# A change to a kernel

A Trainium2 kernel in raw Bass. Each change is traced through the code before it is run; then its result is given, and at the end why.

## The inputs

From the reference program:

~~~python
kernel_name = 'mk_vit_tower_cls_d1_tok_img768_r4_0d3323'
~~~

The reference program's inputs, by name, type and shape:

~~~text
x: float32 [16, 128, 128, 3]
cls_tok: float32 [1, 1, 192]
L0_tok_W: float32 [768, 192]
L0_tok_b: float32 [192]
L0_attn_w_qkv: float32 [192, 768]
L0_attn_temp: float32 [12, 1]
L0_attn_w_out: float32 [768, 192]
L0_attn_b_out: float32 [192]
L0_ffn_ln1_g: float32 [192]
L0_ffn_ln1_b: float32 [192]
L0_ffn_W1: float32 [768, 192]
L0_ffn_b1: float32 [768]
L0_ffn_ln2_g: float32 [768]
L0_ffn_ln2_b: float32 [768]
L0_ffn_W2: float32 [192, 768]
L0_ffn_b2: float32 [192]
L0_ffn_sparsity: float32 []
~~~

## The kernel

This version passes the check below. Parts that the changes do not touch are left out, as marked.

~~~python
from contextlib import ExitStack
import numpy as np
import concourse.bass as bass
from concourse import mybir
from concourse.alu_op_type import AluOpType as ALU
ACT = mybir.ActivationFunctionType
AX = mybir.AxisListType
F32 = mybir.dt.float32
BF16 = mybir.dt.bfloat16
I32 = mybir.dt.int32
F16 = mybir.dt.float16
U16 = mybir.dt.uint16
P = 128
BATCH = 16
PATCHES = 64
SEQ = PATCHES + 1
D = 192
HALF = D // 2
HID = 768
C = HID // P
HEADS = 12
IPT = P // PATCHES
TILES = BATCH // IPT
EPS = 1e-5
N_W = HID * D
WCOLS = N_W // P
HI_ROUNDS = 15
LO_ROUNDS = 16
ROUNDS = HI_ROUNDS + LO_ROUNDS
FOLD = SEQ // 2
BIG = 3.0e38
LIFT = 2.0 ** 127
ROUND_MAGIC = 1.5 * 2.0 ** 23
MCH = WCOLS // P
ONES_CH = 2
# ... lines 36 to 42 stand in the diff
def head_row(h):
    c = h // 2
    return 32 * (c % 4) + 2 * (c // 4) + h % 2
def vit_block(nc, x_t, cls_tok, tok_w, rows3, w_qkv, temp_cols, w_out, ln1_gb, w1_flat, w1_t, b1,
              ln2_gb, w2_t, sparsity, head_cols, rows_ident, out):
    ctx = ExitStack()
    with ctx:
# ... lines 50 to 53 left out
        def sem(name):
            return ctx.enter_context(nc.semaphore(name))
# ... lines 56 to 59 left out
        wqkv_sb = sb("wqkv_sb", [HALF, 2, HID])
        wout_sb = sb("wout_sb", [P, C, D])
        temp_sb = sb("temp_sb", [P, C, 32])
        ln1gb_sb = sb("ln1gb_sb", [HALF, 2, 2])
# ... lines 64 to 77 left out
        hT_all = sb("hT_all", [HALF, 2, TILES * P + 1])
# ... lines 79 to 107 left out
        yT = sb("yT", [HALF + 1, 2, 2, P + BATCH])
        w1q = sb("w1q", [HALF + 1, 2, HID])
        w1t_sb = sb("w1t_sb", [HALF, 2, HID])
        w1neg = sb("w1neg", [HALF, 2, HID])
        gb1_s = sb("gb1_s", [HALF, 2, 2])
        gb2_s = sb("gb2_s", [P, 2, C])
# ... lines 114 to 117 left out
        bet_b = sb("bet_b", [P, C, P])
# ... lines 119 to 130 left out
        absw = sb("absw", [P, 2, WCOLS])
        hi16 = sb("hi16", [P, 2, WCOLS], U16)
        lo16 = sb("lo16", [P, 2, WCOLS], U16)
        wide = sb("wide", [P, 2, WCOLS])
        cmask = sb("cmask", [P, 2, WCOLS], BF16)
# ... lines 136 to 147 left out
        sel = sb("sel", [P, 12, 2])
# ... lines 149 to 156 left out
        cnt_all = ps_c[:, 4:6]
# ... lines 158 to 166 left out
        ffn_in = sem("ffn_in")
# ... lines 168 to 209 left out
        yn_turned = sem("yn_turned")
        yT_ready = sem("yT_ready")
        crow_in_h1 = sem("crow_in_h1")
        hid_done = sem("hid_done")
# ... lines 214 to 226 left out
        part_copied = sem("part_copied")
        count_done = sem("count_done")
        base_ready = sem("base_ready")
# ... lines 230 to 236 stand in the diff
        tern_step = sem("tern_step")
        scale_ready = sem("scale_ready")
        gb_ready = sem("gb_ready")
        w2g_ready = sem("w2g_ready")
        bet_ready = sem("bet_ready")
# ... lines 242 to 244 left out
        N_FFN = 4
        CLS = TILES
        JOBS = [(t, 0, P) for t in range(TILES)]
        JOBS.insert(CLS_WITH + 1, (CLS, P, BATCH))
        NJ = len(JOBS)
        starts = [EARLY + TILES + sum(map(len, ATTN_PLAN[:i])) for i in range(len(ATTN_PLAN))]
        rounds_of = {i: {place: starts[i] + k for k, place in enumerate(places)}
                     for i, places in enumerate(ATTN_PLAN)}
        block = ctx.enter_context(nc.Block())
        def job(i):
            t, col, n = JOBS[i]
            return t, CLS_WITH if t == CLS else t, col, n, h1c[:] if t == CLS else h1[:, t, :]
        def last_job(t):
            return t + 2 if t >= CLS_WITH else t + 1
        def width(t):
            return P + BATCH if t == CLS_WITH else P
        def stores_before(i, j):
            return sum(1 if t == CLS else IPT for t, _, _ in JOBS[i:j:2])
        @block.sync
        def _(sp):
# ... lines 265 to 274 left out
            sp.dma_start(w1t_sb[:], w1_t).then_inc(ffn_in, 16)
            sp.dma_start(w1q[HALF:HALF + 1, 1, :], b1).then_inc(ffn_in, 16)
            sp.dma_start(ln1gb_sb[:], ln1_gb).then_inc(ffn_in, 16)
            sp.dma_start(ln2gb_sb[:], ln2_gb).then_inc(ffn_in, 16)
# ... lines 279 to 292 left out
        def ffn_turn_bank(j):
            return ps_c if j % 2 == 0 else ps_l
# ... lines 295 to 301 left out
        def _(pe):
# ... lines 303 to 319 left out
            def embed(t, ks):
                if ks[0] == 0:
                    if t == 0:
                        pe.wait_ge(tokw_in, 16)
                    if t >= 3:
                        pe.wait_ge(h0_ready, t - 2)
                    pe.wait_ge(x_in[t], 16)
                dst = embed_bank(t)[:, 0:D]
                for k in ks:
                    last = nc.tensor.matmul(dst, x_sb[:, t, k, :], tokw_sb[:, k, :],
                                            start=(k == 0), stop=(k == C - 1))
                if ks[-1] == C - 1:
                    last.then_inc(tok_done, 1)
# ... lines 333 to 341 left out
            def project(t, cs):
                if cs[0] == 0:
                    pe.wait_ge(hT_ready, t + 2)
                    if t == 0:
                        pe.wait_ge(wqkv_in, 16)
                    else:
                        pe.wait_ge(w_copied, t)
                n = P + 1 if t == 0 else P
                at = t * P + (t > 0)
                for c in cs:
                    for k in range(2):
                        last = nc.tensor.matmul(ps_w[:, c // 3, (c % 3) * n:(c % 3 + 1) * n],
                                                wqkv_sb[:, k, c * P:(c + 1) * P], hT_all[:, k, at:at + n],
                                                start=(k == 0), stop=(k == 1))
                if cs[-1] == C - 1:
                    last.then_inc(w_done, 1)
# ... lines 358 to 371 left out
            def spread(t, cs):
                if cs[0] == 0:
                    pe.wait_ge(pi_ready, t + 1)
                    if t == 0:
                        pe.wait_ge(h0_ready, TILES)
                        pe.wait_ge(hT_ready, TILES + 1)
                    else:
                        pe.wait_ge(inv_sum_ready, t)
                for c in cs:
                    last = nc.tensor.matmul(ps_b[:, c // 3, (c % 3) * 2 * (SEQ + 1):(c % 3 + 1) * 2 * (SEQ + 1)],
                                            hrows_sb[:, c, :], pi[:, :, :].rearrange("h b n -> h (b n)"),
                                            start=True, stop=True)
                if cs[-1] == C - 1:
                    last.then_inc(spread_done, 1)
            def combine(t, cs):
                if cs[0] == 0:
                    pe.wait_ge(oT_ready, t + 1)
                    if t == 0:
                        pe.wait_ge(attn_in, 16 * N_ATTN)
                    if t >= 1:
                        pe.wait_ge(h1_ready, t)
                for c in cs:
                    last = nc.tensor.matmul(ps_o[:, 0:D], oT[:, t % 2, c, :], wout_sb[:, c, :],
                                            start=(c == 0), stop=(c == C - 1))
                if cs[-1] == C - 1:
                    last.then_inc(out_done, 1)
# ... lines 398 to 404 left out
            def beta_row():
                pe.wait_ge(tern_step, 4)
                pe.wait_ge(bet_ready, 1)
# ... lines 408 to 415 left out
            def turn_yn(t):
                pe.wait_ge(yn_ready, t + 1)
                if t == 0:
                    pe.wait_ge(gb_ready, 2)
                if t == 1:
                    pe.wait_ge(exp_done, 2 * TILES)
                if t >= 2:
                    pe.wait_ge(yT_ready, 2 * (t - 1))
                if t == CLS_WITH:
                    pe.wait_ge(ync_ready, 1)
                bank = ffn_turn_bank(t)
                for k in range(2):
                    at = 128 + k * width(t)
                    last = nc.tensor.transpose(bank[0:HALF, at:at + P], yn[:, t % 2, k * HALF:(k + 1) * HALF], ident)
                    if t == CLS_WITH:
                        last = nc.tensor.transpose(bank[0:HALF, at + P:at + P + BATCH],
                                                   ync[:, k * HALF:(k + 1) * HALF], ident[0:BATCH, 0:BATCH])
                last.then_inc(yn_turned, 1)
            def hidden(t):
                n = width(t)
                pe.wait_ge(yT_ready, 2 * (t + 1))
                if t == 0:
                    pe.wait_ge(tern_step, 2)
# ... lines 439 to 443 left out
                for c in range(C):
                    for k in range(2):
                        last = nc.tensor.matmul(hidden_bank(t)[:, c // 3, (c % 3) * n:(c % 3 + 1) * n],
                                                w1q[0:HALF + k, k, c * P:(c + 1) * P], yT[0:HALF + k, t % 2, k, 0:n],
                                                start=(k == 0), stop=(k == 1))
                last.then_inc(hid_done, 1)
            def contract(i):
                _, ht, at, n, _ = job(i)
# ... lines 452 to 459 left out
                for c in range(C):
                    nc.tensor.matmul(dst[0:n, 0:D + 1], gl[:, ht % 2, c, at:at + n], w2g[:, c, :],
                                     start=(c == 0), stop=(c == C - 1))
                pe.wait_ge(gsum_ready, ht + 1)
                nc.tensor.matmul(dst[0:n, D + 1:D + 2], gsum[:, ht % 2, at:at + n], ones[:, 0:1],
                                 start=True, stop=True).then_inc(ffn_done, 1)
            pe.wait_ge(ones_set, 4)
            embed(0, range(C))
            for r in range(EARLY):
                count(r)
                embed(1, range(3 * r, 3 * r + 3))
                total(r)
# ... lines 472 to 490 stand in the diff
            for s in range(TILES):
                rr = rounds_of.get(s, {})
                ahead = s + 1 < TILES
# ... lines 494 to 499 left out
                if 1 <= s < TILES - 1:
                    project(s + 1, range(1, 2))
                if 0 in rr:
                    total(rr[0])
                if ahead:
                    project(s + 1, range(2 if s > 0 else 4, 5))
                if 1 in rr:
                    count(rr[1])
                if ahead:
                    project(s + 1, range(5, C))
                if 1 in rr:
                    total(rr[1])
                if s >= 2:
                    combine(s - 2, range(0, 3))
# ... lines 514 to 526 stand in the diff
                    count(rr[3])
                if s >= 2:
                    combine(s - 2, range(4, 5))
                if 3 in rr:
                    total(rr[3])
                if s >= 2:
                    combine(s - 2, range(5, C))
                if ahead:
                    logits(s + 1)
                if s + 2 < TILES:
                    project(s + 2, range(0, 1))
            turn_yn(0)
            hidden(0)
            combine(TILES - 2, range(C))
# ... lines 541 to 544 left out
            combine(TILES - 1, range(C))
# ... lines 546 to 558 left out
        def _(act):
# ... lines 560 to 565 left out
            def signs_of(r):
# ... lines 567 to 570 left out
                with nc.allow_low_precision(reason="whole numbers up to WCOLS are exact in float16"):
                    nc.scalar.activation(signs[:], keys[:, 1, ONES_COLS:], ACT.Sign, bias=cand[:, 1:2], scale=-1.0,
                                         accum_out=part[:, 1:2])
            def copy_part(r):
                act.wait_ge(part_done, r + 1)
                nc.scalar.copy(part[:, 0:4:3], cnt_part).then_inc(part_copied, 1)
            def copy_hT(f):
                act.wait_ge(hn_turned, f + 1)
                src = turn_bank(f)[0:HALF, 0:2 * P].rearrange("p (k n) -> p k n", k=2)
                if f == 0:
                    nc.scalar.copy(hT_all[:, :, P:P + 1], src[:, :, 0:1]).then_inc(hT_ready, 1)
                else:
                    at = (f - 1) * P + (f > 1)
                    nc.scalar.copy(hT_all[:, :, at:at + P], src).then_inc(hT_ready, 1)
# ... lines 585 to 594 left out
            def square_w(t):
# ... lines 596 to 598 left out
                for src, at in w_parts(t):
                    last = nc.scalar.activation(at(wsq), src, ACT.Square)
                last.then_inc(wsq_ready, 1)
            def copy_w(t):
                if t >= 2:
                    act.wait_ge(wwp_ready, t - 1)
                for src, at in w_parts(t):
                    last = nc.scalar.copy(at(w_s), src)
                last.then_inc(w_copied, 1)
            def exps(t):
                act.wait_ge(nmx_ready, t + 1)
                for b in range(IPT):
                    nc.scalar.activation(ex[:, b, :], ps_l[:, b * SEQ:(b + 1) * SEQ], ACT.Exp, bias=nmx[:, b:b + 1],
                                         accum_out=sm[:, b:b + 1]).then_inc(exp_done, 1)
            def scale_pi(t):
                act.wait_ge(rsm_ready, t + 1)
                if t >= 1:
                    act.wait_ge(spread_done, t)
# ... lines 617 to 622 stand in the diff
                if t >= 2:
                    act.wait_ge(ffn_done, last_job(t - 2))
                src = hidden_bank(t)[:, :, 0:3 * n].rearrange("p k (c n) -> p k c n", n=n)
                dst = gl[:, t % 2, :, 0:n].rearrange("p (k c) n -> p k c n", k=2)
# ... lines 627 to 631 left out
            def gamma_w2():
                act.wait_ge(gb_ready, 2)
                act.wait_ge(tern_step, 4)
                for c in range(C):
                    nc.scalar.activation(w2g[:, c, 0:D], w2q[:, c, :], ACT.Copy, scale=gb2_s[:, 0, c:c + 1])\
                        .then_inc(w2g_ready, 1)
            for r in range(EARLY):
                signs_of(r)
                copy_part(r)
            for t in range(TILES):
                r = EARLY + t
# ... lines 643 to 654 stand in the diff
                    nc.scalar.activation(hi_value[:, m, :], hi16[:, m, :], ACT.Copy, scale=65536.0)\
                        .then_inc(hi_value_ready, 1)
                if t in (1, 2):
                    m = t - 1
                    nc.scalar.activation(absw[:, m, :], flat[m], ACT.Abs, accum_out=asum[:, m:m + 1])\
                        .then_inc(abs_done, 1)
            for s in range(TILES):
                rr = rounds_of.get(s, {})
                ahead = s + 1 < TILES
# ... lines 664 to 674 left out
                if ahead:
                    square_w(s + 1)
                if s == LAST_ROUNDS:
                    copy_part(ROUNDS)
                if 2 in rr:
                    signs_of(rr[2])
                    copy_part(rr[2])
                if ahead:
                    copy_w(s + 1)
# ... lines 684 to 692 stand in the diff
            def rstd_front(f):
                i = f % 2
                n = BATCH if f == 0 else P
# ... lines 696 to 698 left out
                nc.gpsimd.tensor_scalar(rs0[0:n, i, 0:1], mv0[0:n, i, 1:2], EPS, None, ALU.add).then_inc(rs0_step, 1)
# ... lines 700 to 702 left out
            def add_bias(f):
                pool.wait_ge(hn_ready, f + 1)
                if f == 0:
                    nc.gpsimd.tensor_tensor(h0c[:], h0c[:], bout_sb[0:BATCH, :], ALU.add).then_inc(bias_in_h0, 1)
                else:
                    nc.gpsimd.tensor_tensor(h0[:, f - 1, :], h0[:, f - 1, :], bout_sb, ALU.add)\
                        .then_inc(bias_in_h0, 1)
            def spread_cls():
                pool.wait_ge(wcls_copied, 1)
                for i in range(2):
                    for b in range(IPT):
# ... lines 714 to 716 left out
                        nc.gpsimd.tensor_tensor(
                            wsq[:, i, :, :, PATCHES].rearrange("p k (c b) -> p k c b", b=IPT)[:, :, :, b],
                            wcls[:], wcls[:], ALU.mult).then_inc(wcls_spread, 1)
            def dots(t):
# ... lines 721 to 723 left out
                nc.gpsimd.tensor_tensor(wwp[:], w_s[:, t % 2], wp[:, t % 2], ALU.mult).then_inc(wwp_ready, 1)
                pool.wait_ge(wwp_ready, t + 1)
                nc.gpsimd.tensor_tensor(wwp[:, :, :, 0:FOLD], wwp[:, :, :, 0:FOLD], wwp[:, :, :, SEQ - FOLD:SEQ],
                                        ALU.add).then_inc(wwp_folded, 1)
            def plus_one(t):
                pool.wait_ge(ds_ready, t + 1)
                pool.wait_ge(inv_sum_ready, t + 1)
                nc.gpsimd.tensor_tensor(att[:, 0, :], ds[:], inv_sum[:], ALU.mult).then_inc(att_step, 1)
                pool.wait_ge(att_step, 2 * t + 1)
                nc.gpsimd.tensor_scalar(att[:, 1, :], att[:, 0, :], -1.0, -1.0, ALU.mult, ALU.add)\
                    .then_inc(att_step, 1)
            def attend(t):
                pool.wait_ge(att_ready, t + 1)
                if t >= 2:
                    pool.wait_ge(out_done, t - 1)
                src = wp[:, t % 2].rearrange("p k j n -> p (k j) n")
                dst = oT[:, t % 2, :, :].rearrange("p c (b n) -> p (c b) n", b=IPT)
                nc.gpsimd.tensor_tensor(dst, src[:, :, 0:PATCHES],
                                        att[:, 2, :].unsqueeze(2).to_broadcast([P, 12, PATCHES]), ALU.mult)\
                    .then_inc(oT_ready, 1)
                nc.gpsimd.tensor_tensor(ocls[:, :, IPT * t:IPT * (t + 1)],
                                        src[:, :, PATCHES].rearrange("p (c b) -> p c b", b=IPT),
                                        att[:, 2, :].rearrange("p (c b) -> p c b", b=IPT), ALU.mult)\
                    .then_inc(ocls_ready, 1)
            def rstd_mid(t):
                n = BATCH if t == CLS else P
                pool.wait_ge(st1_step, 2 * t + 2)
                nc.gpsimd.tensor_scalar(rs1[0:n, t, 0:1], mv1[0:n, t, 1:2], 1.0 + EPS, EPS * EPS, ALU.mult, ALU.add)\
# ... lines 752 to 755 left out
            def moments(i):
# ... lines 757 to 761 left out
                nc.gpsimd.tensor_tensor(ms[0:n, b, 0:1], mom[0:n, b, 0:1], mom[0:n, b, 0:1], ALU.mult)\
                    .then_inc(ms_step, 1)
                pool.wait_ge(ms_step, 5 * i + 1)
                nc.gpsimd.tensor_tensor(ms[0:n, b, 1:2], mom[0:n, b, 1:2], ms[0:n, b, 0:1], ALU.subtract)\
                    .then_inc(ms_step, 1)
                pool.wait_ge(ms_step, 5 * i + 2)
                nc.gpsimd.tensor_scalar(ms[0:n, b, 0:1], ms[0:n, b, 1:2], 0.0, EPS, ALU.max, ALU.add)\
# ... lines 769 to 773 left out
                nc.gpsimd.tensor_tensor(ms[0:n, b, 3:4], mom[0:n, b, 0:1], ms[0:n, b, 2:3], ALU.mult)\
                    .then_inc(ms_step, 1)
            def add_crow(i):
# ... lines 777 to 782 left out
                nc.gpsimd.tensor_tensor(h, h, crow[0:n, :], ALU.add).then_inc(crow_in_h1, 1)
# ... lines 784 to 786 left out
            pool.wait_ge(row_in, 32)
            rstd_front(0)
            add_bias(0)
# ... lines 790 to 807 stand in the diff
            for i in range(NJ):
                add_crow(i)
                moments(i)
        @block.vector
        def _(dve):
# ... lines 813 to 819 left out
            nc.vector.memset(yT[HALF:HALF + 1, :, 1, :], 1.0).then_inc(memsets, 1)
# ... lines 821 to 828 left out
            def q_op(ins):
                steps[0] += 1
                ins.then_inc(q_step, 1)
                dve.wait_ge(q_step, steps[0])
            def col(i):
                return qs[:, i:i + 1]
            q_op(nc.vector.tensor_scalar(col(0), q_sb[:], float(N_W - 1), None, ALU.mult))
            q_op(nc.vector.tensor_scalar(col(1), col(0), ROUND_MAGIC, None, ALU.add))
            q_op(nc.vector.tensor_scalar(col(1), col(1), ROUND_MAGIC, None, ALU.subtract))
            q_op(nc.vector.tensor_tensor(col(2), col(1), col(0), ALU.is_gt))
            q_op(nc.vector.tensor_tensor(col(2), col(1), col(2), ALU.subtract))
            q_op(nc.vector.tensor_scalar(col(4), col(2), 0.0, float(N_W - 1), ALU.max, ALU.min))
            q_op(nc.vector.tensor_scalar(col(8), col(4), 2.0, None, ALU.mult))
            q_op(nc.vector.tensor_tensor(col(3), col(0), col(2), ALU.subtract))
            q_op(nc.vector.tensor_scalar(col(6), col(3), -1.0, 1.0, ALU.mult, ALU.add))
            q_op(nc.vector.tensor_scalar(col(7), col(3), 0.0, None, ALU.is_gt))
            q_op(nc.vector.tensor_tensor(col(7), col(2), col(7), ALU.add))
            q_op(nc.vector.tensor_scalar(col(5), col(7), 0.0, float(N_W - 1), ALU.max, ALU.min))
# ... lines 847 to 851 left out
            def step(r):
                return 2.0 ** ((HI_ROUNDS if r < HI_ROUNDS else ROUNDS) - 1 - r)
            def masks(r):
# ... lines 855 to 859 left out
                nc.vector.tensor_scalar(cmask[:, 1, 0:ONES_COLS], keys[:, 1, 0:ONES_COLS], cand[:, 1:2], None,
                                        ALU.is_lt).then_inc(mask_ready, 1)
                set_base(r)
            def set_base(r):
                nc.vector.tensor_scalar(base[:, r % 2, :], cand[:], step(r) / 2, None, ALU.subtract).then_inc(base_ready, 1)
# ... lines 865 to 868 left out
            def next_cand(r):
                dve.wait_ge(rise_ready, r + 1)
                dve.wait_ge(base_ready, r + 1)
                nc.vector.tensor_tensor(cand[:], base[:, r % 2, :], rise[:], ALU.add).then_inc(cand_ready, 1)
            def next_masks(r):
# ... lines 874 to 877 left out
                elif r + 1 < ROUNDS:
# ... lines 879 to 881 left out
                    nc.vector.tensor_scalar(cmask[:, 1, 0:ONES_COLS], keys[:, 1, 0:ONES_COLS], rise[:, 1:2],
                                            base[:, r % 2, 1:2], ALU.subtract, ALU.is_lt).then_inc(mask_ready, 1)
                    dve.wait_ge(cand_ready, cands(r + 1))
                    set_base(r + 1)
            def low_keys():
                nc.vector.tensor_tensor(hi_f[:], cand[:], cand_off[:], ALU.subtract).then_inc(low_step, 1)
                dve.wait_ge(low_step, 1)
                nc.vector.tensor_scalar(hi_top[:], hi_f[:], 65536.0, None, ALU.mult).then_inc(low_step, 1)
                dve.wait_ge(low_step, 2)
                dve.wait_ge(hi_value_ready, 2)
                for m in range(2):
                    v = flat[m].bitcast(U16).rearrange("p (n e) -> p n e", e=2)
                    nc.vector.scalar_tensor_tensor(wide[:, m, :], hi_value[:, m, :], hi_top[:, m:m + 1], v[:, :, 0],
                                                   ALU.subtract, ALU.add).then_inc(low_step, 1)
# ... lines 896 to 910 left out
            def take_tok(t):
                dve.wait_ge(tok_done, t + 1)
                src = embed_bank(t)[:, 0:D]
                nc.vector.tensor_tensor(h0[:, t, :], src, tokb_sb, ALU.add).then_inc(h0_ready, 1)
            def norm_front(f):
# ... lines 916 to 921 left out
                nc.vector.tensor_scalar(hn[0:n, i, :], src, mv0[0:n, i, 0:1], rs0[0:n, i, 1:2],
                                        ALU.subtract, ALU.mult).then_inc(hn_ready, 1)
            def temp_cols_in():
                dve.wait_ge(attn_in, 16 * N_ATTN)
                nc.vector.tensor_tensor(tcols[:], hcols_sb[:], temp_sb[:], ALU.mult).then_inc(tcols_ready, 1)
            def norms(t):
                dve.wait_ge(wsq_ready, t + 1)
                if t == 0:
                    dve.wait_ge(wcls_spread, 4 * IPT)
                nc.vector.tensor_reduce(n2[:], wsq[:, t % 2].rearrange("p k j n -> p (k j) n"), AX.X, ALU.add)\
                    .then_inc(norm_step, 1)
            def guard_norms(t):
                dve.wait_ge(norm_step, 3 * t + 1)
                nc.vector.tensor_scalar(inv[:, 0, :], n2[:], 1e-24, None, ALU.max).then_inc(norm_step, 1)
            def invert_norms(t):
                dve.wait_ge(norm_step, 3 * t + 2)
                nc.vector.reciprocal(inv[:, 1, :], inv[:, 0, :]).then_inc(norm_step, 1)
            def place_norms(t):
                dve.wait_ge(norm_step, 3 * t + 3)
                if t == 0:
                    dve.wait_ge(tcols_ready, 1)
                if t >= 1:
                    dve.wait_ge(logits_done, t)
                nc.vector.tensor_tensor(invm[:, :, :].rearrange("p (c b) h -> p c b h", b=IPT),
                                        tcols[:, :, :].unsqueeze(2).to_broadcast([P, C, IPT, 32]),
                                        inv[:, 1, :].rearrange("p (c b) -> p c b", b=IPT).unsqueeze(3)
                                        .to_broadcast([P, C, IPT, 32]), ALU.mult).then_inc(invm_ready, 1)
            def row_max(t):
                dve.wait_ge(logits_done, t + 1)
                nc.vector.tensor_reduce(nmx[:], ps_l[:, 0:IPT * SEQ].rearrange("p (b n) -> p b n", n=SEQ),
                                        AX.X, ALU.max, negate=True).then_inc(nmx_ready, 1)
            def soft_scale(t):
                dve.wait_ge(exp_done, 2 * (t + 1))
                nc.vector.reciprocal(rsm[:], sm[:]).then_inc(rsm_ready, 1)
            def sum_guard(t):
                dve.wait_ge(pi_scaled, 2 * (t + 1))
                nc.vector.tensor_scalar(sp[:, 1, :], sp[:, 0, :], 1e-8, None, ALU.add).then_inc(sp_ready, 1)
            def invert_sum(t):
                dve.wait_ge(sp_ready, t + 1)
                nc.vector.reciprocal(pi[:, :, SEQ], sp[:, 1, :]).then_inc(pi_ready, 1)
            def spread_view():
                return ps_b[:, :, 0:6 * (SEQ + 1)].rearrange("p k (j n) -> p k j n", n=SEQ + 1)
            def weigh(t):
                dve.wait_ge(spread_done, t + 1)
                dve.wait_ge(w_copied, t + 1)
                if t >= 2:
                    dve.wait_ge(ocls_ready, t - 1)
                nc.vector.tensor_tensor(wp[:, t % 2], w_s[:, t % 2], spread_view()[:, :, :, 0:SEQ], ALU.mult)\
                    .then_inc(wp_ready, 1)
                if t >= 1:
                    dve.wait_ge(att_step, 2 * t)
                nc.vector.tensor_copy(inv_sum[:].rearrange("p (k j) -> p k j", k=2), spread_view()[:, :, :, SEQ])\
                    .then_inc(inv_sum_ready, 1)
            def sum_dots(t):
                dve.wait_ge(wwp_folded, t + 1)
                if t >= 1:
                    dve.wait_ge(att_step, 2 * t)
                nc.vector.tensor_reduce(ds[:], wwp[:, :, :, 0:SEQ - FOLD].rearrange("p k j n -> p (k j) n"),
                                        AX.X, ALU.add).then_inc(ds_ready, 1)
            def invert_att(t):
                dve.wait_ge(att_step, 2 * t + 2)
                if t >= 1:
                    dve.wait_ge(ocls_ready, t)
                nc.vector.reciprocal(att[:, 2, :], att[:, 1, :]).then_inc(att_ready, 1)
            def take_out(t):
                n = P if t < TILES else BATCH
                src = h0[:, t, :] if t < TILES else h0c[:]
                dve.wait_ge(out_done, t + 1)
                dve.wait_ge(bias_in_h0, min(t + 2, TILES + 1))
                nc.vector.tensor_tensor(h1[:, t, :] if t < TILES else h1c[:], ps_o[0:n, 0:D], src, ALU.add)\
                    .then_inc(h1_ready, 1)
            def stats_mid(t):
                n = P if t < TILES else BATCH
                dve.wait_ge(h1_ready, t + 1)
                nc.vector.bn_stats(st1[0:n, t % 2, :], h1[:, t, :] if t < TILES else h1c[:]).then_inc(st1_step, 1)
            def aggr_mid(t):
                n = P if t < TILES else BATCH
                dve.wait_ge(st1_step, 2 * t + 1)
                nc.vector.bn_aggr(mv1[0:n, t, :], st1[0:n, t % 2, :]).then_inc(st1_step, 1)
            done = [0]
# ... lines 1002 to 1009 stand in the diff
                sel_op(nc.vector.tensor_copy(bits[:, 1, :], hi_f[:]))
                sel_op(nc.vector.tensor_scalar(bits[:, 2, :], bits[:, 1, :], 16, None, ALU.logical_shift_left))
                sel_op(nc.vector.tensor_tensor(bits[:, 3, :], bits[:, 2, :], bits[:, 0, :], ALU.bitwise_or))
                dve.wait_ge(abs_done, 2)
                for m in range(2):
# ... lines 1015 to 1047 stand in the diff
            def ternary_2():
                nc.vector.tensor_scalar(w2neg, w2f_sb[:], below(1), None, ALU.is_lt).then_inc(tern_step, 1)
                dve.wait_ge(tern_step, 3)
                nc.vector.scalar_tensor_tensor(w2q, w2f_sb[:], above(1), w2neg,
                                               ALU.is_gt, ALU.subtract).then_inc(tern_step, 1)
            def scale_gb():
                dve.wait_ge(scale_ready, 1)
                dve.wait_ge(ffn_in, 16 * N_FFN)
# ... lines 1056 to 1065 stand in the diff
                nc.vector.tensor_scalar(cg[:], ps_t[:, D:2 * D], -1.0, None, ALU.mult).then_inc(rows_ready, 1)
            def norm_mid(t):
                src, dst, n = (h1c[:], ync[:], BATCH) if t == CLS else (h1[:, t, :], yn[:, t % 2, :], P)
                dve.wait_ge(rs1_step, 2 * t + 2)
                if 2 <= t < TILES:
# ... lines 1071 to 1086 stand in the diff
                if t >= 2:
                    dve.wait_ge(ffn_done, last_job(t - 2))
                nc.vector.tensor_reduce(gsum[:, t % 2, 0:n], glsq[:, t % 2, :, 0:n].rearrange("p c n -> p n c"),
                                        AX.X, ALU.add).then_inc(gsum_ready, 1)
            def take_moments(i):
# ... lines 1092 to 1095 left out
                nc.vector.tensor_scalar(mom[0:n, i % 2, :], contract_bank(i)[0:n, D:D + 2], 1.0 / HID, None, ALU.mult)\
                    .then_inc(mom_ready, 1)
            def finish(i):
# ... lines 1099 to 1104 left out
                nc.vector.scalar_tensor_tensor(fin[0:n, b, :], cg[0:n, :], ms[0:n, b, 3:4], h, ALU.mult, ALU.add)\
                    .then_inc(fin_step, 1)
                dve.wait_ge(fin_step, 2 * i + 1)
                nc.vector.scalar_tensor_tensor(fin[0:n, b, :], contract_bank(i)[0:n, 0:D], ms[0:n, b, 2:3],
                                               fin[0:n, b, :], ALU.mult, ALU.add).then_inc(fin_step, 1)
# ... lines 1110 to 1113 left out
            for r in range(EARLY):
                test(r)
                next_cand(r)
                next_masks(r)
                if r == 0:
                    norm_front(0)
            for t in range(TILES):
# ... lines 1121 to 1144 stand in the diff
                    next_masks(before[3])
                if s >= 1 and 3 not in before:
                    weigh(s - 1)
                row_max(s)
                if 3 in before:
                    weigh(s - 1)
                soft_scale(s)
# ... lines 1152 to 1154 left out
                if s == 1:
                    nc.vector.tensor_scalar(w_scale[:], asum_all, 1.0 / N_W, None, ALU.mult).then_inc(scale_ready, 1)
                    sum_guard(s)
                    invert_sum(s)
                if 0 in rr:
                    next_masks(rr[0])
                if s != 1:
                    sum_guard(s)
                if s >= 3:
                    take_out(s - 3)
                if s != 1:
                    invert_sum(s)
                if s >= 3:
                    stats_mid(s - 3)
                    aggr_mid(s - 3)
                if 1 in rr:
                    test(rr[1])
                    next_cand(rr[1])
# ... lines 1173 to 1223 stand in the diff
            aggr_mid(CLS)
            norm_mid(CLS)
            for t in range(TILES):
                take_moments(last_job(t) - 1 - (t == CLS_WITH))
                if t + 3 < TILES:
                    norm_mid(t + 3)
# ... lines 1230 to 1237 stand in the diff
def kernel(x, cls_tok, L0_tok_W, L0_tok_b, L0_attn_w_qkv, L0_attn_temp, L0_attn_w_out, L0_attn_b_out, L0_ffn_ln1_g,
           L0_ffn_ln1_b, L0_ffn_W1, L0_ffn_b1, L0_ffn_ln2_g, L0_ffn_ln2_b, L0_ffn_W2, L0_ffn_b2, L0_ffn_sparsity):
    import concourse.bacc as _bacc
# ... lines 1241 to 1248 left out
    for h in range(HEADS):
        at = slice(h % 2 * PATCHES, (h % 2 + 1) * PATCHES)
        head_cols[at, h // 2, head_row(h) % 32] = 1
        head_rows[head_row(h), h // 2, at] = 1
        temp_cols[h // 2, head_row(h) % 32] = np.asarray(L0_attn_temp).reshape(-1)[h]
    ins = {
# ... lines 1255 to 1258 left out
        "w_qkv": chunks(L0_attn_w_qkv, HALF),
        "temp_cols": temp_cols,
        "w_out": chunks(L0_attn_w_out, P),
        "ln1_gb": np.stack([np.asarray(a).reshape(2, HALF).T for a in (L0_ffn_ln1_g, L0_ffn_ln1_b)], axis=1),
        "w1_flat": np.asarray(L0_ffn_W1).reshape(P, WCOLS),
        "w1_t": chunks(np.asarray(L0_ffn_W1).T, HALF),
# ... lines 1265 to 1273 left out
    for name, a in ins.items():
# ... lines 1275 to 1281 left out
~~~

## The check

Each version is built for the chip and then run in the instruction-level simulator with its race detector on. The run must end, and the outputs must be finite and agree with the reference within bounds. A version can fail by a data race, a semaphore race, a deadlock, NaN or inf, wrong values, a read of memory that it has not written, or a refusal by the build. The simulator fills memory that was never written with NaN and refuses most reads of bytes that still belong to an earlier tile. The race detector takes semaphore waits and drains, with what follows from them, as order. Queue order serves between TensorE's matmuls and transposes, except in the row-tile case below; on another engine it does not order a compute instruction's write after an earlier compute instruction's read, whatever the distance. It also counts as data races, when nothing orders them, two engines on one PSUM bank and 32-partition quadrant, reads included; two matmuls from different row tiles of one tiling mode into one bank and quadrant; and two Pool instructions in which different Q7 cores both read or both write the same 16 partitions, the cores being counted from each operand's start partition. A wait on an engine's compute instruction covers its earlier compute instructions. Most reads of SBUF or PSUM bytes last written under another tensor's name are refused, padding included.

## Change 1, to the kernel above

~~~diff
--- before.py
+++ after.py
@@ -36,7 +36,7 @@
 ONES_COLS = ONES_CH * P
 EARLY = 2
 ATTN_PLAN = [(0, 1, 2, 3), (0, 2, 3), (0, 1, 2, 3), (0, 1, 2, 3), (0, 1, 2, 3), (0, 1)]
-assert EARLY + TILES + sum(map(len, ATTN_PLAN)) == ROUNDS
+assert EARLY + TILES + sum(map(len, ATTN_PLAN)) == ROUNDS and len(ATTN_PLAN) == TILES - 2
 LAST_ROUNDS = len(ATTN_PLAN) - 1
 PROJECT_0 = 2
 CLS_WITH = 3
@@ -230,7 +230,7 @@
         rise_ready = sem("rise_ready")
         hi_value_ready = sem("hi_value_ready")
         low_step = sem("low_step")
-        sel_step2 = sem("sel_step2")
+        select_step = sem("select_step")
         next_ready = sem("next_ready")
         next_all = sem("next_all")
         thresh_ready = sem("thresh_ready")
@@ -472,19 +472,15 @@
             pe.wait_ge(consts_in, 16)
             for t in range(TILES):
                 if 1 <= t < TILES - 1:
-                    embed(t + 1, range(3, C))
+                    embed(t + 1, range(2, C))
                 if t + 2 < TILES:
-                    embed(t + 2, range(0, 3))
-                if t == PROJECT_0:
-                    project(0, range(0, 3))
-                elif t == TILES - 2:
-                    project(1, range(0, 1))
-                elif t == TILES - 1:
-                    project(1, range(1, 4))
+                    embed(t + 2, range(0, 2))
+                if PROJECT_0 <= t < PROJECT_0 + 3:
+                    project(0, range(2 * (t - PROJECT_0), 2 * (t - PROJECT_0) + 2))
+                elif t >= TILES - 2:
+                    project(1, range(2 * (t - TILES + 2), 2 * (t - TILES + 2) + 2))
                 count(EARLY + t)
                 turn_hn(t)
-                if t == PROJECT_0 + 1:
-                    project(0, range(3, C))
                 total(EARLY + t)
             logits(0)
             turn_hn(TILES)
@@ -514,13 +510,15 @@
                 if s == LAST_ROUNDS:
                     count(ROUNDS, both=True)
                     total(ROUNDS, both=True)
-                spread(s, range(0, 1))
+                at = C - 1 if s == 1 else 1
+                spread(s, range(0, at))
                 if 2 in rr:
                     count(rr[2])
-                spread(s, range(1, 2))
+                spread(s, range(at, at + 1))
                 if 2 in rr:
                     total(rr[2])
-                spread(s, range(2, C))
+                if at + 1 < C:
+                    spread(s, range(at + 1, C))
                 if s >= 2:
                     combine(s - 2, range(3, 4))
                 if 3 in rr:
@@ -617,6 +615,20 @@
                 for b in range(IPT):
                     nc.scalar.activation(pi[:, b, 0:SEQ], ex[:, b, :], ACT.Copy, scale=rsm[:, b:b + 1],
                                          accum_out=sp[:, 0, b:b + 1]).then_inc(pi_scaled, 1)
+            def spread_beta():
+                act.wait_ge(gb_ready, 2)
+                nc.scalar.copy(bet_b[:], gb2_s[:, 1, :].unsqueeze(2).to_broadcast([P, C, P])).then_inc(bet_ready, 1)
+            def take_yT(t):
+                n = width(t)
+                act.wait_ge(yn_turned, t + 1)
+                if t == 0:
+                    act.wait_ge(gb_ready, 2)
+                if t >= 2:
+                    act.wait_ge(hid_done, t - 1)
+                for k in range(2):
+                    nc.scalar.activation(yT[0:HALF, t % 2, k, 0:n], ffn_turn_bank(t)[0:HALF, 128 + k * n:128 + (k + 1) * n],
+                                         ACT.Identity, scale=gb1_s[:, 0, k:k + 1], bias=gb1_s[:, 1, k:k + 1])\
+                        .then_inc(yT_ready, 1)
             def gelu(t):
                 n = width(t)
                 act.wait_ge(hid_done, t + 1)
@@ -643,12 +655,11 @@
                 signs_of(r)
                 copy_part(r)
                 copy_hT(t)
-                if t == PROJECT_0 + 2:
+                if t == PROJECT_0 + 3:
                     act.wait_ge(w_done, 1)
                     nc.scalar.copy(wcls[:], ps_w[:, :, 0:3 * (P + 1)].rearrange("p k (c n) -> p k c n", n=P + 1)
                                    [:, :, :, P]).then_inc(wcls_copied, 1)
                     square_w(0)
-                if t == PROJECT_0 + 3:
                     copy_w(0)
                 if t >= TILES - 2:
                     m = t - (TILES - 2)
@@ -684,9 +695,15 @@
                 if 3 in rr:
                     signs_of(rr[3])
                     copy_part(rr[3])
+            act.wait_ge(memsets, 3)
+            take_yT(0)
+            spread_beta()
+            take_yT(1)
             gelu(0)
             gamma_w2()
             for t in range(1, TILES):
+                if t + 1 < TILES:
+                    take_yT(t + 1)
                 gelu(t)
         @block.gpsimd
         def _(pool):
@@ -790,18 +807,18 @@
             for t in range(TILES):
                 rstd_front(t + 1)
                 add_bias(t + 1)
-                if t == PROJECT_0 + 2:
+                if t == PROJECT_0 + 3:
                     spread_cls()
             for t in range(TILES):
                 dots(t)
                 if t >= 2:
                     rstd_mid(t - 2)
-                plus_one(t)
-                attend(t)
                 if t == LAST_ROUNDS:
                     pool.wait_ge(next_ready, 1)
                     nc.gpsimd.partition_all_reduce(sel[:, 2, :], sel[:, 1, :], P, bass.bass_isa.ReduceOp.max)\
                         .then_inc(next_all, 1)
+                plus_one(t)
+                attend(t)
             rstd_mid(TILES - 2)
             rstd_mid(TILES - 1)
             rstd_mid(CLS)
@@ -1002,8 +1019,8 @@
             s_lo = bits[:, 3, :].bitcast(F32)
             def sel_op(ins):
                 done[0] += 1
-                ins.then_inc(sel_step2, 1)
-                dve.wait_ge(sel_step2, done[0])
+                ins.then_inc(select_step, 1)
+                dve.wait_ge(select_step, done[0])
             def lower_statistic():
                 dve.wait_ge(cand_ready, ROUNDS + 2)
                 sel_op(nc.vector.tensor_tensor(bits[:, 0, :], cand[:], cand_off[:], ALU.subtract))
@@ -1015,33 +1032,46 @@
                     last = nc.vector.tensor_scalar(cmask[:, m, :], absw[:, m, :], s_lo[:, m:m + 1], LIFT,
                                                    ALU.is_le, ALU.mult)
                 last.then_inc(mask_ready, 1)
-            def next_statistic():
-                for m in range(2):
-                    nc.vector.tensor_tensor_reduce(out=wide[:, m, :], in0=cmask[:, m, :], in1=absw[:, m, :],
-                                                   scale=1.0, scalar=BIG, op0=ALU.add, op1=ALU.min,
-                                                   accum_out=sel[:, 0, m:m + 1]).then_inc(sel_step2, 1)
-                    done[0] += 1
-                dve.wait_ge(sel_step2, done[0])
+            def smallest_above(m):
+                nc.vector.tensor_tensor_reduce(out=wide[:, m, :], in0=cmask[:, m, :], in1=absw[:, m, :],
+                                               scale=1.0, scalar=BIG, op0=ALU.add, op1=ALU.min,
+                                               accum_out=sel[:, 0, m:m + 1]).then_inc(select_step, 1)
+            def negate_next():
+                dve.wait_ge(select_step, 6)
                 nc.vector.tensor_scalar(sel[:, 1, :], sel[:, 0, :], -1.0, None, ALU.mult).then_inc(next_ready, 1)
-            def thresholds():
+            def compare_counts():
                 dve.wait_ge(count_done, ROUNDS + 1)
-                sel_op(nc.vector.tensor_scalar(sel[:, 3, :], cnt_all, 0.5, col(5), ALU.mult, ALU.is_gt))
-                sel_op(nc.vector.tensor_tensor(sel[:, 4, :], sel[:, 3, :], s_lo, ALU.mult))
-                sel_op(nc.vector.tensor_scalar(sel[:, 5, :], sel[:, 3, :], 1.0, None, ALU.subtract))
-                sel_op(nc.vector.tensor_scalar(sel[:, 8, :], s_lo, col(6), None, ALU.mult))
+                nc.vector.tensor_scalar(sel[:, 3, :], cnt_all, 0.5, col(5), ALU.mult, ALU.is_gt).then_inc(select_step, 1)
+            def choose_low():
+                dve.wait_ge(select_step, 7)
+                nc.vector.tensor_tensor(sel[:, 4, :], sel[:, 3, :], s_lo, ALU.mult).then_inc(select_step, 1)
+                nc.vector.tensor_scalar(sel[:, 5, :], sel[:, 3, :], 1.0, None, ALU.subtract).then_inc(select_step, 1)
+                nc.vector.tensor_scalar(sel[:, 8, :], s_lo, col(6), None, ALU.mult).then_inc(select_step, 1)
+            def choose_next():
                 dve.wait_ge(next_all, 1)
-                sel_op(nc.vector.tensor_tensor(sel[:, 6, :], sel[:, 5, :], sel[:, 2, :], ALU.mult))
-                sel_op(nc.vector.tensor_tensor(sel[:, 7, :], sel[:, 4, :], sel[:, 6, :], ALU.add))
-                sel_op(nc.vector.tensor_scalar(sel[:, 9, :], sel[:, 7, :], col(3), None, ALU.mult))
-                sel_op(nc.vector.tensor_tensor(sel[:, 10, :], sel[:, 8, :], sel[:, 9, :], ALU.add))
-                sel_op(nc.vector.tensor_scalar(sel[:, 11, :], sel[:, 10, :], -1.0, None, ALU.mult))
+                dve.wait_ge(select_step, 9)
+                nc.vector.tensor_tensor(sel[:, 6, :], sel[:, 5, :], sel[:, 2, :], ALU.mult).then_inc(select_step, 1)
+            def take_chosen():
+                dve.wait_ge(select_step, 11)
+                nc.vector.tensor_tensor(sel[:, 7, :], sel[:, 4, :], sel[:, 6, :], ALU.add).then_inc(select_step, 1)
+            def weigh_chosen():
+                dve.wait_ge(select_step, 12)
+                nc.vector.tensor_scalar(sel[:, 9, :], sel[:, 7, :], col(3), None, ALU.mult).then_inc(select_step, 1)
+            def threshold():
+                dve.wait_ge(select_step, 13)
+                nc.vector.tensor_tensor(sel[:, 10, :], sel[:, 8, :], sel[:, 9, :], ALU.add).then_inc(select_step, 1)
+            def negative_threshold():
+                dve.wait_ge(select_step, 14)
+                nc.vector.tensor_scalar(sel[:, 11, :], sel[:, 10, :], -1.0, None, ALU.mult).then_inc(select_step, 1)
             def above(m, n=P):
                 return sel[0:n, 10, m:m + 1]
             def below(m, n=P):
                 return sel[0:n, 11, m:m + 1]
+            def negatives_1():
+                dve.wait_ge(ffn_in, 16 * N_FFN)
+                dve.wait_ge(select_step, 15)
+                nc.vector.tensor_scalar(w1neg[:], w1t_sb[:], below(0, HALF), None, ALU.is_lt).then_inc(tern_step, 1)
             def ternary_1():
-                dve.wait_ge(ffn_in, 16 * N_FFN)
-                nc.vector.tensor_scalar(w1neg[:], w1t_sb[:], below(0, HALF), None, ALU.is_lt).then_inc(tern_step, 1)
                 dve.wait_ge(tern_step, 1)
                 nc.vector.scalar_tensor_tensor(w1q[0:HALF], w1t_sb[:], above(0, HALF), w1neg[:],
                                                ALU.is_gt, ALU.subtract).then_inc(tern_step, 1)
@@ -1056,10 +1086,6 @@
                 nc.vector.tensor_scalar(gb1_s[:], ln1gb_sb[:], w_scale[0:HALF, 0:1], None, ALU.mult)\
                     .then_inc(gb_ready, 1)
                 nc.vector.tensor_scalar(gb2_s[:], ln2gb_sb[:], w_scale[:, 1:2], None, ALU.mult).then_inc(gb_ready, 1)
-            def spread_beta():
-                dve.wait_ge(gb_ready, 2)
-                nc.vector.tensor_copy(bet_b[:], gb2_s[:, 1, :].unsqueeze(2).to_broadcast([P, C, P]))\
-                    .then_inc(bet_ready, 1)
             def common_rows():
                 dve.wait_ge(rows_done, 1)
                 nc.vector.tensor_tensor(crow[:], ps_t[:, 0:D], b2_sb, ALU.add).then_inc(rows_ready, 1)
@@ -1071,16 +1097,6 @@
                     dve.wait_ge(yn_turned, t - 1)
                 nc.vector.tensor_scalar(dst, src, mv1[0:n, t, 0:1], rs1[0:n, t, 1:2], ALU.subtract, ALU.mult)\
                     .then_inc(ync_ready if t == CLS else yn_ready, 1)
-            def take_yT(t):
-                n = width(t)
-                dve.wait_ge(yn_turned, t + 1)
-                if t >= 2:
-                    dve.wait_ge(hid_done, t - 1)
-                for k in range(2):
-                    nc.vector.tensor_scalar(yT[0:HALF, t % 2, k, 0:n],
-                                            ffn_turn_bank(t)[0:HALF, 128 + k * n:128 + (k + 1) * n],
-                                            gb1_s[:, 0, k:k + 1], gb1_s[:, 1, k:k + 1], ALU.mult, ALU.add)\
-                        .then_inc(yT_ready, 1)
             def sum_squares(t):
                 n = width(t)
                 dve.wait_ge(glsq_ready, t + 1)
@@ -1121,24 +1137,23 @@
                 take_tok(t)
                 test(EARLY + t)
                 stats_front(t + 1)
-                if t == PROJECT_0 + 4:
+                if t == PROJECT_0 + 5:
                     guard_norms(0)
                 next_cand(EARLY + t)
-                if t == PROJECT_0 + 4:
+                if t == PROJECT_0 + 5:
                     invert_norms(0)
                 aggr_front(t + 1)
                 next_masks(EARLY + t)
-                if t == PROJECT_0 + 4:
+                if t == PROJECT_0 + 5:
                     place_norms(0)
                 norm_front(t + 1)
                 if t == PROJECT_0 + 1:
                     temp_cols_in()
-                if t == PROJECT_0 + 3:
+                if t == PROJECT_0 + 4:
                     norms(0)
-            for s in range(TILES):
-                rr = rounds_of.get(s, {})
+            for s in range(LAST_ROUNDS + 1):
+                rr = rounds_of[s]
                 before = rounds_of.get(s - 1, {})
-                ahead = s + 1 < TILES
                 if 3 in before:
                     test(before[3])
                     next_cand(before[3])
@@ -1173,51 +1188,74 @@
                     next_masks(rr[1])
                 if s == LAST_ROUNDS:
                     lower_statistic()
-                elif s == LAST_ROUNDS + 1:
-                    next_statistic()
-                if ahead:
-                    norms(s + 1)
+                norms(s + 1)
                 if 2 in rr:
                     test(rr[2])
-                if ahead:
-                    guard_norms(s + 1)
+                guard_norms(s + 1)
                 if 2 in rr:
                     next_cand(rr[2])
-                if ahead:
-                    invert_norms(s + 1)
+                invert_norms(s + 1)
                 if 2 in rr:
                     next_masks(rr[2])
-                if ahead:
-                    place_norms(s + 1)
+                place_norms(s + 1)
                 if s >= 1:
                     sum_dots(s - 1)
                     invert_att(s - 1)
-                if s == LAST_ROUNDS + 1:
-                    thresholds()
-                elif s == LAST_ROUNDS + 2:
-                    scale_gb()
-                    ternary_1()
-                    norm_mid(0)
-            weigh(TILES - 1)
-            take_yT(0)
+            s = TILES - 2
+            scale_gb()
+            weigh(s - 1)
+            row_max(s)
+            take_out(s - 3)
+            stats_mid(s - 3)
+            soft_scale(s)
+            aggr_mid(s - 3)
+            smallest_above(0)
+            sum_guard(s)
+            smallest_above(1)
+            invert_sum(s)
+            negate_next()
+            norms(s + 1)
+            compare_counts()
+            guard_norms(s + 1)
+            choose_low()
+            invert_norms(s + 1)
+            choose_next()
+            place_norms(s + 1)
+            take_chosen()
+            sum_dots(s - 1)
+            weigh_chosen()
+            take_out(s - 2)
+            threshold()
+            stats_mid(s - 2)
+            negative_threshold()
+            invert_att(s - 1)
+            aggr_mid(s - 2)
+            norm_mid(0)
+            weigh(s)
+            row_max(s + 1)
+            negatives_1()
+            soft_scale(s + 1)
+            ternary_1()
+            sum_guard(s + 1)
+            take_out(s - 1)
+            invert_sum(s + 1)
+            stats_mid(s - 1)
+            sum_dots(s)
+            aggr_mid(s - 1)
+            norm_mid(1)
+            invert_att(s)
             ternary_2()
-            take_out(TILES - 3)
-            stats_mid(TILES - 3)
-            aggr_mid(TILES - 3)
-            spread_beta()
-            norm_mid(1)
-            take_yT(1)
-            take_out(TILES - 2)
-            stats_mid(TILES - 2)
-            aggr_mid(TILES - 2)
-            sum_dots(TILES - 1)
+            weigh(s + 1)
+            take_out(s)
+            stats_mid(s)
             norm_mid(2)
-            invert_att(TILES - 1)
+            aggr_mid(s)
+            sum_dots(s + 1)
             common_rows()
-            take_yT(2)
-            take_out(TILES - 1)
-            stats_mid(TILES - 1)
-            aggr_mid(TILES - 1)
+            invert_att(s + 1)
+            take_out(s + 1)
+            stats_mid(s + 1)
+            aggr_mid(s + 1)
             sum_squares(0)
             take_out(CLS)
             stats_mid(CLS)
@@ -1230,8 +1268,6 @@
                 finish(last_job(t) - 1 - (t == CLS_WITH))
                 if t + 1 < TILES:
                     sum_squares(t + 1)
-                if t + 3 < TILES:
-                    take_yT(t + 3)
                 if t == CLS_WITH:
                     take_moments(last_job(t) - 1)
                     finish(last_job(t) - 1)
~~~

### Trace

1. Hunks in order.
- The assert adds `len(ATTN_PLAN) == TILES - 2`. TILES = 16/2 = 8 and the plan has 6 entries.
- `sel_step2` is renamed `select_step`.
- PE front loop: embed is split at 2 and project(0)/project(1) are spread two chunks at a time.
- PE attention loop: the `spread` split point becomes `at`.
- ACT gains `spread_beta` (bet_b) and `take_yT` (yT, ps_c/ps_l). wcls/square_w(0)/copy_w(0) move to t = 5.
- Pool: `spread_cls` moves to t = 5, and the all-reduce moves before plus_one(5).
- DVE: selection is split into small functions with literal waits. spread_beta and take_yT are removed. norms(0) and its followers move one trip later. The loop stops after s = 5 and the rest is written out with `s = TILES - 2` = 6.

2. Do the front projections cover every chunk? PROJECT_0 = 2 gives project(0) chunks 0-1, 2-3, 4-5 at t = 2, 3, 4, so w_done reaches 1 at t = 4. ACT waits for it at t = 5. project(1) takes 0-1 at t = 6 and 2-3 at t = 7, and the s = 0 trip continues with range(4,5) and range(5,C). project(1, range(0,..)) waits w_copied 1, from copy_w(0) at ACT t = 5. Embed: t = 0 gives embed(2, 0..1), t = 1 gives embed(2, 2..5) and embed(3, 0..1). All chunks are covered.

3. Do the literal select_step values fit? lower_statistic makes four sel_op steps: 4. smallest_above(0) and (1): 6, the value negate_next waits for. compare_counts: 7. choose_low adds three: 8 (column 4), 9 (column 5), 10 (column 8). choose_next waits 9, which is column 5, and makes 11. take_chosen waits 11, weigh_chosen 12, threshold 13, negative_threshold 14, and negatives_1 waits 15. Every increment is from DVE in order, so no wait is ambiguous. cmask, written by lower_statistic, is covered before smallest_above by `dve.wait_ge(norm_step, 3 * t + 1)` in guard_norms(6), which follows those writes.

4. Can the moved all-reduce block Pool? At t = 5 Pool does dots(5) (weigh(5) is earlier on DVE), then rstd_mid(3), which waits st1_step 8 from aggr_mid(3), before negate_next. It then waits next_ready 1. DVE choose_next waits next_all 1 and only afterwards runs sum_dots(5), which plus_one(5) needs. No cycle here.

5. ACT take_yT: ACT.Identity computes scale*in + bias, the Trainium skill's ScalarE formula, with [96,1] pointer operands and a PSUM input read by ScalarE, which is legal. gb1_s is written by scale_gb and waited through `act.wait_ge(gb_ready, 2)`. The reuse of yT waits hid_done t-1. Row 96, set by a DVE memset, reaches hidden(0) through tern_step 2, a later DVE increment. Turn bank reuse is held by `pe.wait_ge(yT_ready, 2 * (t - 1))`.

6. Now the unrolled DVE order against PE, for s = 6. take_out(3) waits out_done 4, which combine(3) gives in PE trip 5. invert_sum(6) comes before place_norms(7). take_out(4) waits out_done 5, given by combine(4, range(5,C)) in PE trip 6, after spread(6). spread(6) needs pi_ready 7 (invert_sum(6), already issued) and inv_sum_ready 6 (weigh(5), already issued). That closes.

7. Next stretch: weigh(6), row_max(7), negatives_1, soft_scale(7), ternary_1, sum_guard(7), then `take_out(s - 1)` = take_out(5), then `invert_sum(s + 1)` = invert_sum(7). Can take_out(5) pass? It executes `dve.wait_ge(out_done, t + 1)`, that is out_done >= 6.

The sixth out_done increment comes from combine(5). `if cs[-1] == C - 1: last.then_inc(out_done, 1)` puts it only on the call with range(5,C), with C = 6. combine(s - 2) = combine(5) belongs to PE trip s = 7. That trip runs combine(5, range(0,3)), then `spread(s, range(0, at))` with at = 1, and only then ranges (3,4), (4,5) and (5,C).

spread(7) begins with `pe.wait_ge(pi_ready, t + 1)`, pi_ready >= 8. pi_ready comes from `nc.vector.reciprocal(pi[:, :, SEQ], ...)` in invert_sum, once per tile, so the eighth is invert_sum(7). On DVE that stands behind take_out(5).

8. Could another producer or an earlier PE call break the cycle? In trips 2..7 the combine pieces are conditioned only on `s >= 2`, with no exception for 7. The omitted lines 494-499 precede the first piece, combine(5, range(0,3)), so they do not complete combine(5) before it. Combine calls after the loop are for tiles 6 and 7. The printed trips give out_done 1 to 5 for combine(0)..combine(4), reached in trips 2..6. The value stays at 5 while PE sits at spread(7), and pi_ready stays at 7 while DVE sits at take_out(5). In the old order take_out(4) stood between sum_guard(7) and invert_sum(7) and needed only out_done 5, so the new index is what forms the cycle.

9. The remaining tail: norm_mid(2) waits yn_turned 1 after weigh(7) and take_out(6), and take_out(6) needs combine(6), fed by invert_att(6), which is earlier. These would be consistent if reached. Whether the omitted wait at lines 439-443 adds anything is not shown.

10. Weighing: counts, new ACT operands and the Pool order hold on the printed lines. The one fault is certain on any schedule: DVE waits for out_done 6, PE waits for pi_ready 8, and each is produced behind the other's wait. The forecast is a deadlock in the s = 7 portion, before any output comparison.

Verdict before the run: it deadlocks (chance of passing: 3 in 100).

### Result

The version deadlocked.

~~~text
DeadlockException: Deadlock detected!
simulate(): machine quiescent with 5 timeline(s) still parked — deadlock:
  Core 0: DVE waits for PE, PE waits for DVE.
  Core 0: DVE is stuck at I-2722 (EventSemaphore, just before kernel.py:1008): out_done (Sem152) is 5 and must be >= 6. PE I-1053 (Matmult, kernel.py:394) would add 1, but comes 9 instructions after I-1044, where PE is stuck; 3 more instructions would add to it.
  Core 0: PE is stuck at I-1044 (EventSemaphore, just before kernel.py:381): pi_ready (Sem141) is 7 and must be >= 8. DVE I-2725 (Reciprocal, kernel.py:978) would add 1, but comes 2 instructions after I-2722, where DVE is stuck.
  Core 0: PL is stuck at I-1854 (EventSemaphore, just before kernel.py:748): ds_ready (Sem148) is 6 and must be >= 7. DVE I-2730 (TensorReduce, kernel.py:996) would add 1, but comes 5 instructions after I-2722, where DVE is stuck; 1 more instruction would add to it.
  Core 0: SP is stuck at I-70 (DMACopy, kernel.py:285): fin_step (Sem168) is 0 and must be >= 2. DVE I-2791 (TensorScalarPtr, kernel.py:1121) would add 1, but comes 41 instructions after I-2722, where DVE is stuck; 17 more instructions would add to it.
  Core 0: ACT is stuck at I-1585 (EventSemaphore, just before kernel.py:629): yn_turned (Sem159) is 0 and must be >= 1. PE I-1057 (Matmult, kernel.py:429) would add 1, but comes 12 instructions after I-1044, where PE is stuck; 7 more instructions would add to it.
~~~

## Trying a fix

Step 7 of the trace already found it: `take_out(s - 1)` holds DVE at out_done 5 of 6, ahead of the reciprocal in `invert_sum(s + 1)` that raises pi_ready to 8 for spread(7). The repair here is to issue that reciprocal first; PE's shared loop can then stay unchanged.

~~~diff
--- before.py
+++ after.py
@@ -1238,6 +1238,6 @@
             ternary_1()
             sum_guard(s + 1)
+            invert_sum(s + 1)
             take_out(s - 1)
-            invert_sum(s + 1)
             stats_mid(s - 1)
             sum_dots(s)
~~~

With invert_sum(7) first, spread(7) has pi_ready 8 and inv_sum_ready 7 from weigh(6), so PE reaches the end of combine(5). Its oT_ready 6 rests on invert_att(5), already issued. take_out(5) still precedes its statistics, and take_out(6) follows invert_att(6). No count changes. The remaining risk is the tail never yet reached: left-out PE lines around turn_yn(1) and beta_row against the moved take_yT and spread_beta on ACT. Chance of passing: 81 in 100.

The patched version passed the check.

The run confirms that the swap removes the deadlock and that the left-out PE lines cause none in the tail; the patched version was not run on a chip. It cures the fault and adds no wait. It gives up `take_out(s - 1)` as work between `sum_guard(s + 1)` and `invert_sum(s + 1)`. By the code, finishing combine(5) before spread(7) on PE would also serve; that was not run.

## Why change 1 failed

The rule comes from the code: two in-order streams deadlock when each stands at a wait for an increment that the other issues only behind its own unmet wait. One such wait alone is harmless if the other engine can reach its increment. The old loop stood at the same place with `take_out(s - 3)`, tile 4, whose combine PE had finished in the trip before, so the wait there could be met. A chip would hang too, since the semaphore waits are unsatisfiable.

The trace in hindsight. The forecast was right, and steps 7 and 8 decided it. Step 1 has a slip that does not bear on the verdict: `copy_w(0)` already stood at t = 5 (`PROJECT_0 + 3`), and only the wcls copy and `square_w(0)` moved there. Step 8 leaned partly on omitted lines 494-499 completing no combine(5); the count and PE's position in the message settle that. The checks of `select_step` (waits 6 to 15), the moved all-reduce and the ACT `take_yT` recount correctly; the patched version leaves those lines unchanged, and it passes. The trace named no second fault, and the run showed none.

To carry over. When a software-pipelined loop's last trips are written out and a consumer is moved one tile earlier, compare each wait's new value with the count the other engine can reach before it needs an increment that this engine issues only behind that wait.
